# A change to a kernel

A Trainium2 kernel in raw Bass. Each change is traced through the code before it is run; then its result is given, and at the end why.

## The inputs

From the reference program:

~~~python
kernel_name = 'mk_adj_preln_d2_adj_r2_659172'
_drawn_inputs = setup_inputs
def setup_inputs(seed: int=0):
    np.random.seed(seed)
    _w = jnp.asarray
    def _rec_inputs():
        import jax
        import jax.numpy as jnp
        _gk = jax.random.key(seed)
        x = -0.0005207 + 1.001 * jax.random.normal(jax.random.fold_in(_gk, 1), (8192, 128), jnp.float32)
        _a = jax.random.bernoulli(jax.random.fold_in(_gk, 2), 0.00195312, (8192, 8192))
        _a = jnp.logical_or(_a, jnp.swapaxes(_a, -1, -2))
        _a = jnp.logical_or(_a, jnp.eye(8192, dtype=bool))
        _af = _a.astype(jnp.float32)
        adj = _af
        return (x, adj)
    x, adj = _rec_inputs()
    def _L0_gnn_setup():
        import jax, jax.numpy as jnp
        import numpy as np
        N = 4096
        D = 128
        ALPHA = 0.2
        NEG_INF = -9000000000000000.0
        key = jax.random.key(seed)
        k1, k2, k3, k4, k5, k6 = jax.random.split(key, 6)
        inputs = jax.random.normal(k1, (N, D), dtype=jnp.float32)
        adj = (jax.random.uniform(k2, (N, N)) < 32.0 / N).astype(jnp.float32)
        adj = jnp.maximum(adj, jnp.eye(N, dtype=jnp.float32))
        cmt_weight = jax.random.uniform(k3, (N, 1), dtype=jnp.float32)
        W = jax.random.normal(k4, (D, D), dtype=jnp.float32) * (1.0 / np.sqrt(D))
        a1 = jax.random.normal(k5, (D, 1), dtype=jnp.float32) * 0.1
        a2 = jax.random.normal(k6, (D, 1), dtype=jnp.float32) * 0.1
        return {'inputs': inputs, 'adj': adj, 'cmt_weight': cmt_weight, 'W': W, 'a1': a1, 'a2': a2}
    _L0_gnn_all = _L0_gnn_setup()
    _L0_gnn_in = {k: v for k, v in _L0_gnn_all.items() if k in ('cmt_weight', 'W', 'a1', 'a2')}
    del _L0_gnn_all
    def _L1_gnn_setup():
        import jax, jax.numpy as jnp
        import numpy as np
        N = 10000
        D = 128
        F = 128
        K = F // 8
        key = jax.random.key(seed)
        k1, k2, k3, k4, k5 = jax.random.split(key, 5)
        h = jax.random.normal(k1, (N, D), dtype=jnp.float32)
        adj = jax.random.uniform(k2, (N, N), dtype=jnp.float32)
        W1 = jax.random.normal(k3, (D, K), dtype=jnp.float32) * 0.05
        W2 = jax.random.normal(k4, (K, D, F), dtype=jnp.float32) * 0.05
        b = jax.random.normal(k5, (K, F), dtype=jnp.float32) * 0.05
        return {'h': h, 'adj': adj, 'W1': W1, 'W2': W2, 'b': b}
    _L1_gnn_all = _L1_gnn_setup()
    _L1_gnn_in = {k: v for k, v in _L1_gnn_all.items() if k in ('W1', 'W2', 'b')}
    del _L1_gnn_all
    return {'x': x, 'adj': adj, 'L0_gnn_cmt_weight': _L0_gnn_in['cmt_weight'], 'L0_gnn_W': _L0_gnn_in['W'], 'L0_gnn_a1': _L0_gnn_in['a1'], 'L0_gnn_a2': _L0_gnn_in['a2'], 'L1_gnn_W1': _L1_gnn_in['W1'], 'L1_gnn_W2': _L1_gnn_in['W2'], 'L1_gnn_b': _L1_gnn_in['b']}
def setup_inputs(seed=0):
    import zlib
    import numpy as np
    out = dict(_drawn_inputs(seed))
    spreads = {}
    factors = {'L0_gnn_a1': 6.427, 'L1_gnn_b': 6.357}
    for name, (base, spread) in spreads.items():
        noise = np.random.default_rng([zlib.crc32(name.encode()), seed]).standard_normal(out[name].shape)
        drawn = base * np.exp(spread * noise) if base else spread * noise
        out[name] = jnp.asarray(drawn.astype(out[name].dtype))
    for name, factor in factors.items():
        out[name] = (out[name] * factor).astype(out[name].dtype)
    return out
~~~

## The kernel

This version passes the check below. Parts that the changes do not touch are left out, as marked.

~~~python
from contextlib import ExitStack
import concourse.bass as bass
from concourse import mybir
FP32 = mybir.dt.float32
BF16 = mybir.dt.bfloat16
FP32R = mybir.dt.float32r
U8 = mybir.dt.uint8
U16 = mybir.dt.uint16
ALU = mybir.AluOpType
ACT = mybir.ActivationFunctionType
AX = mybir.AxisListType
EPS = 1e-5
SLOPE = 0.2
EDGE = 64.0
def build(nc, x, adj, W, a1, a2, W1, W2, b, out):
    N, D = x.shape
    K = W1.shape[1]
    P = 128
    T = 8
    BLK = P * T
    NB = N // BLK
    NT = NB * T
    C = T // 2
    HB = 512
    IT = NB // 2
    HT = T // 2
    assert NB == T and BLK == 2 * HB and D == P
    SQ = 32
    A = P // SQ
    COLS = BLK // A
    GR = SQ * T
    adj_v = adj.rearrange("(g r t) n -> g r t n", r=SQ, t=T)
    x_v = x.rearrange("(g r t) f -> g r t f", r=SQ, t=T)
    out_v = out.rearrange("(g r t) f -> g r t f", r=SQ, t=T)
    assert GR == COLS and IT * 2 * A == N // GR
    def group(ib, c):
        return ib // 2 * (2 * A) + ib % 2 + 2 * c
    zrow_d = nc.dram_tensor("zrow_d", [NT, P], FP32).ap()
# ... lines 39 to 45 stand in the diff
            return ctx.enter_context(nc.sbuf_tensor(name, shape, dt))
        def bank(name):
            return ctx.enter_context(nc.psum_tensor(name, [P, HB], FP32))
        def sem(name):
            return ctx.enter_context(nc.semaphore(name))
        adj_sb = sb("adj_sb", [P, A, HT * BLK])
        wh_mask = sb("wh_mask", [P, NT * (D + 2) + BLK * T // 2])
# ... lines 53 to 56 left out
        p_sb = sb("p_sb", [P, 4, BLK])
        prod = sb("prod", [P, K, D])
        zb = sb("zb", [P, 2, BLK])
        ut = sb("ut", [P, T, D + 1])
        small = sb("small", [P, HB + D])
# ... lines 62 to 64 left out
        ident = sb("ident", [P, P])
        zeros16 = sb("zeros16", [P, P], BF16)
        ones = sb("ones", [P, P])
        eps = sb("eps", [P, 1])
        xt = sb("xt", [P, T, D])
# ... lines 70 to 80 left out
        bcol = sb("bcol", [P, NT])
        qcol = sb("qcol", [P, NT])
        zcol = sb("zcol", [P, NT])
# ... lines 84 to 86 left out
        gmm = sb("gmm", [P, 2])
        shifts = sb("shifts", [P, 3])
        hsum = sb("hsum", [P, 2 * NB])
        hsum1 = sb("hsum1", [P, 1])
# ... lines 91 to 95 left out
        wh = whx[:, :, 0:D]
        fcol = whx[:, :, D:D + 2]
        w_sb = wx_sb[:, 0:D]
        wa = wx_sb[:, D:D + 2]
        m8 = wh_mask[:, NT * (D + 2):].bitcast(U8).rearrange("p (s c x) -> p s c x", s=2, c=A)
        m8_squares = wh_mask[:, NT * (D + 2):].rearrange("p (h c t s y) -> p h c t y s", h=2, c=A, t=T, s=SQ)
        mt_squares = mt[:, :, :, :].rearrange("p s c n -> p (s c n)").bitcast(FP32)\
            .rearrange("p (h y t c r) -> p h c t y r", h=2, y=2, t=T, c=A)
        mtb = mt[:, :, :, :].rearrange("p s c n -> p (s c n)").bitcast(U8)\
            .rearrange("p (s c n b) -> p s c n b", s=2, c=2, b=4)
# ... lines 106 to 116 stand in the diff
        rstd8 = p_sb[:, 3, NT * 9:NT * 10]
        adj_halves = adj_sb[:, :, :].rearrange("p c (t h n) -> p c t h n", t=T, h=2)
        masks = adj_sb[:, :, :].rearrange("p s n -> p (s n)").bitcast(U8)\
            .rearrange("p (s i c n b) -> p s i c n b", s=4, i=2, c=2, b=4)
        masks_w = adj_sb[:, :, :].rearrange("p s n -> p (s n)").bitcast(U16)\
            .rearrange("p (s i w) -> p s i w", s=4, i=2)
        keeps = p_sb[:, :, :].rearrange("p s (n f) -> p (s n) f", f=2 * D)
        yT = prod[:, :, :].rearrange("p k f -> p (k f)")
        outs = zb[:, :, :].rearrange("p s (n f) -> p (s n) f", f=D)
        mt_ps = [bank("mt_ps0"), bank("mt_ps1")]
        ot_ps = [bank("ot_ps0"), bank("ot_ps1"), bank("ot_ps2")]
        hw_ps = [bank("hw_ps0"), bank("hw_ps1")]
        u_ps = ot_ps[2]
        h_ps = bank("h_ps")
        zbf = zb[:, :, :].rearrange("p s n -> p (s n)")
        acc_ps = [*mt_ps, *ot_ps[0:2]]
        y_ps = [*hw_ps, u_ps, h_ps]
        ROW = D + 1
# ... lines 135 to 138 left out
        w2_in = sem("w2_in")
        x_in = [sem(f"x_in{i}") for i in range(NB)]
        consts = sem("consts")
        setup_pe = sem("setup_pe")
        setup_act = sem("setup_act")
        setup_dve = sem("setup_dve")
# ... lines 145 to 147 left out
        rstd8_done = sem("rstd8_done")
        xn8_done = sem("xn8_done")
        xnT_done = sem("xnT_done")
        hT_done = sem("hT_done")
# ... lines 152 to 159 stand in the diff
        adj_in = [sem(f"adj_in{c}") for c in range(A)]
        adj_cast = [[sem(f"adj_cast{h}{c}") for c in range(A)] for h in range(2)]
        squared = sem("squared")
        mt_stored = [sem("mt_stored0"), sem("mt_stored1")]
# ... lines 164 to 169 left out
        xt_in = sem("xt_in")
        u_read = sem("u_read")
        x1_step = sem("x1_step")
        mv_done = sem("mv_done")
# ... lines 174 to 186 left out
        msg_out = [sem("msg_out0"), sem("msg_out1")]
        keep_out = [sem("keep_out0"), sem("keep_out1")]
# ... lines 189 to 206 left out
        ORDER = (5, 0, 1, 2, 3, 4, 6, 7)
# ... lines 208 to 215 left out
        def ends_block(jg):
            return isinstance(jg, int) and jg == IT - 1
        def attention_loop(eng, turn, start_block=None, end_block=None, alone=False, loads=False):
            def one_block(ib, finish, last):
                if start_block:
                    start_block(ib, last)
                if alone or not finish:
                    turn(ib * IT, ib, 0, finish, False)
                ahead = 2 if loads and not finish else 1 if alone or not finish else 0
                behind = IT - 2 if loads and last else IT - 1
                if ahead == 2:
                    turn(ib * IT + 1, ib, 1, finish, False)
                with eng.Fori(ahead, behind) as jg:
                    turn(ib * IT + jg, ib, jg, finish, False)
                if behind == IT - 2:
                    turn(ib * IT + behind, ib, behind, finish, False)
                turn(ib * IT + IT - 1, ib, IT - 1, finish, last)
                if end_block:
                    end_block(ib)
            one_block(0, False, False)
            with eng.Fori(0, NB - 2) as before:
                one_block(before + 1, True, False)
            one_block(NB - 1, True, True)
        def load_quadrants(eng, ib, jg, c, quadrants):
            for a in quadrants:
                eng.dma_start(adj_sb[a * SQ:(a + 1) * SQ, c, :].rearrange("r (t n) -> r t n", n=2 * COLS),
                              adj_v[bass.ds(group(ib, c), 1), :, :, bass.ds(jg * 2 * BLK + a * 2 * COLS, 2 * COLS)]
# ... lines 243 to 266 stand in the diff
                sp.wait_ge(mt_stored[p], 16 * 2 * IT)
            def load_messages(s):
                o = ORDER[s]
                sp.dma_start(msgs[:, o * T:(o + 1) * T, :, :].rearrange("p n c f -> p (n c f)").bitcast(FP32),
                             msg_d[:, o * T:(o + 1) * T, :].rearrange("p n f -> p (n f)").bitcast(FP32))\
                  .then_inc(msgs_in[s], 16)
            def load_masks(ii, s):
                q = s % 4
                if isinstance(ii, int) and s >= 4:
                    sp.wait_ge(conv_dve, dve_count(True, (s - 3) * T - 1, 1))
                    sp.wait_ge(conv_act, act_count(True, (s - 3) * T - 1, 1))
                elif not isinstance(ii, int):
                    sp.wait_ge(conv_dve, first_dve + (ii - 1) * NT + (s - 3) * T)
                    sp.sem_inc(past_sp, 1)
                    done = act_count(True, (s + 5) * T - 1, 1) if s < 4 else first_act + (s - 3) * T
                    sp.wait_ge(conv_act, (ii - 1) * NT + done)
                    sp.sem_inc(past_sp, 1)
# ... lines 284 to 286 left out
            def load_kept(ii):
                sp.wait_ge(out_ready, ii * 4 + 4)
                sp.dma_start(keeps[:, :, :], keep_d[:, bass.ds(2 * T * ii, 2 * T), :]).then_inc(keeps_in, 16)
            for s in range(4):
                load_masks(0, s)
            sp.wait_ge(squared, A * NB * NB)
            sp.wait_ge(kept, (ORDER[0] + 1) * T + 2)
            load_messages(0)
            for p in range(2):
                sp.wait_ge(mt_stored[p], 16 * NB * IT)
            for r in range(4):
                sp.wait_ge(p_used[r], 4 * NB * IT)
            for s in range(1, NB - 1):
                sp.wait_ge(kept, (ORDER[s] + 1) * T + 2)
# ... lines 301 to 304 left out
            with sp.Fori(0, NB // 2 - 1) as before:
                for s in range(NB):
                    load_masks(before + 1, s)
                sp.wait_ge(kept, NT + 2)
                load_kept(before + 1)
        @block.gpsimd
        def _(pool):
            pool.sem_inc(prod_read, 1)
            pool.sem_inc(kept, 1)
            pool.memset(ident[:, :], 0.0).then_inc(consts, 1)
            pool.wait_ge(consts, 1)
            pool.affine_select(out=ident[:, :], in_=ident[:, :], compare_op=ALU.not_equal, fill=1.0, base=0,
                               pattern=[[-1, P]], channel_multiplier=1).then_inc(consts, 1)
            pool.memset(zeros16[:, :], 0.0).then_inc(consts, 1)
            pool.memset(ones[:, :], 1.0).then_inc(consts, 1)
            pool.memset(eps[:, :], EPS).then_inc(consts, 1)
            pool.dma_start(w_sb[:, :], W).then_inc(par_in, 16)
            pool.dma_start(a12[:, 0:1], a1).then_inc(par_in, 16)
            pool.dma_start(a12[:, 1:2], a2).then_inc(par_in, 16)
# ... lines 324 to 331 stand in the diff
                pool.wait_ge(keep_out[p], 16 * count)
                pool.sem_inc(kept, 1)
            def fold(m):
                for r, n in enumerate((8, 4, 2)):
                    if r:
                        pool.wait_ge(fold_step, 3 * m + r)
                    pool.tensor_tensor(prod[:, 0:n, :], prod[:, 0:n, :], prod[:, n:2 * n, :], ALU.add)\
                        .then_inc(fold_step, 1)
                pool.wait_ge(fold_step, 3 * m + 3)
                pool.tensor_tensor(msg32[:, :], prod[:, 0, :], prod[:, 1, :], ALU.add).then_inc(prod_read, 1)
            def finish_tile(p, u, m):
# ... lines 343 to 348 left out
                pool.sem_inc(past_pool, 1)
                pool.tensor_copy(high, msg32[:, :]).then_inc(cut_step, 1)
                pool.wait_ge(cut_step, 2 * m + 1)
                pool.tensor_tensor(low, msg32[:, :], high.bitcast(FP32), ALU.subtract).then_inc(cut_step, 1)
                pool.wait_ge(cut_step, 2 * m + 2)
                pool.sem_inc(past_pool, 1)
                pool.dma_start(msg_d[:, bass.ds(m, 1), :].bitcast(FP32), msg[:, p:p + 1, :].bitcast(FP32))\
                    .then_inc(msg_out[p], 16)
                pool.wait_ge(node_copied, 2 * m + 3)
                pool.wait_ge(xn_done, m + 1)
                pool.sem_inc(past_pool, 1)
                pool.dma_start(keep_d[:, bass.ds(m, 1), :], keep[:, p:p + 1, :]).then_inc(keep_out[p], 16)
# ... lines 361 to 381 left out
            for r in range(4):
                pool.wait_ge(p_used[r], 4 * NB * IT)
            for p in range(2):
                pool.wait_ge(mt_stored[p], 16 * NB * IT)
            pool.wait_ge(squared, A * NB * NB)
            for mi in range(T):
# ... lines 388 to 390 left out
                else:
                    pool.wait_ge(keep_out[1 - p], 16 * (u + 1))
                    pool.sem_inc(kept, 1)
# ... lines 394 to 399 left out
                pool.tensor_tensor(msgs[:, m, 1, :], msg32[:, :], msgs[:, m, 0, :].bitcast(FP32), ALU.subtract)\
                    .then_inc(cut_step, 1)
                pool.wait_ge(node_copied, 2 * m + 3)
                pool.wait_ge(xn_done, m + 1)
                pool.dma_start(keep_d[:, m:m + 1, :], keep[:, p:p + 1, :]).then_inc(keep_out[p], 16)
            pool.wait_ge(keep_out[1], 16 * (IT * NB + 1))
# ... lines 406 to 415 stand in the diff
            act.wait_ge(consts, 5)
            act.activation(std[:, :], eps[:, :], ACT.Sqrt)
            act.sem_inc(out_stored, 128)
            def deviation(i):
                act.wait_ge(mv8_done, i + 1)
                act.activation(std8[:, T * i:T * (i + 1)], mv8[:, T * i:T * (i + 1), 1], ACT.Sqrt, bias=eps[:, :])\
                   .then_inc(std8_done, 1)
            def relu_x(i):
                for g in range(2):
# ... lines 425 to 433 stand in the diff
                                   ot_ps[g][:, 0:(t1 - t0) * (D + 2)], ACT.Copy).then_inc(wh_copied, 1)
            def load_upper(i, c):
                if isinstance(i, int) and i >= NB * IT:
                    return
                act.wait_ge(adj_cast[1][c], i)
                load_quadrants(act, i // IT, i % IT, c, (2, 3))
            def cast(c, h, count, squared_before):
                act.wait_ge(adj_in[c], 16 * A * count)
                act.wait_ge(squared, squared_before)
                act.activation(m8[:, h, c, :].rearrange("p (t n) -> p t n", n=COLS), adj_halves[:, c, :, h, :],
                               ACT.Copy, scale=EDGE).then_inc(adj_cast[h][c], 1)
            deviation(0)
            act.wait_ge(setup_pe, 2)
            act.activation(tr_sb[:, :], u_ps[:, 0:D], ACT.Copy).then_inc(setup_act, 1)
            act.activation(w1T, u_ps[0:K, D:2 * D], ACT.Copy).then_inc(setup_act, 1)
            act.wait_ge(setup_pe, 4)
            act.activation(wa[:, :], h_ps[:, 0:2], ACT.Copy).then_inc(setup_act, 1)
            act.activation(wcat[:, K * D + K:], h_ps[:, D:2 * D], ACT.Copy).then_inc(setup_act, 1)
            deviation(1)
            relu_x(0)
            for i in range(NB):
                if i + 2 < NB:
                    deviation(i + 2)
# ... lines 457 to 474 stand in the diff
            act.activation(zT[:, :], h_ps[0:NT, D:D + P], ACT.Copy).then_inc(setup_act, 1)
            act.wait_ge(setup_act, 9)
            act.dma_start(zrow_d, zT[:, :]).then_inc(z_stored, 16)
            def relu_h(m):
                act.wait_ge(hps_done, m + 2)
                act.activation(hT[:, :], h_ps[:, 0:D], ACT.Relu).then_inc(h_done, 1)
            def finish_tile(k, p, u, m, t, pb, cast_ahead=None, relu_done=False):
                if k == 1:
                    act.wait_ge(mv_done, m + 2)
                    act.activation(std[:, :], mv[:, 1:2], ACT.Sqrt, bias=eps[:, :]).then_inc(std_done, 1)
# ... lines 485 to 487 left out
                if k == 2:
# ... lines 489 to 491 left out
                    act.activation(node[:, :], NODE, ACT.Copy).then_inc(node_copied, 1)
                    act.wait_ge(kept, m + 1)
                    act.activation(keep[:, p, D:2 * D], BIAS, ACT.Copy).then_inc(node_copied, 1)
                    act.wait_ge(node_copied, 2 * m + 3)
                    act.wait_ge(prod_read, m + 1)
                if k >= 2:
                    for g in ((0, 1) if k == 2 else (2, 3)):
                        act.wait_ge(hw_done, 4 * m + g + 1)
                        for j in range(4):
                            head = 4 * g + j
# ... lines 502 to 512 stand in the diff
                    act.wait_ge(den_read, ib)
                for h, (t0, t1) in enumerate(GROUPS):
                    if h < 2:
                        act.wait_ge(ot_done, 2 * ib + h + 1)
                    else:
                        act.wait_ge(p_used[3], 4 * IT * (ib + 1))
                    act.activation(ut[:, t0:t1, :].rearrange("p t f -> p (t f)"),
                                   ot_ps[h][:, 0:(t1 - t0) * ROW], ACT.Copy).then_inc(ot_copied, 1)
            def convert(ii, first, t):
                s, r = t // T, t % 2
                for ib in range(2):
                    if not on_dve(first, t, ib):
                        act.wait_ge(masks_in[s % 4], 16 * (ii * (NB // 4) + s // 4 + 1))
                        if not (first and t < 2):
                            act.wait_ge(conv_used[r][ib], ii * (NT // 2) + t // 2)
                        act.activation(mask32[:, r, ib, :], masks[:, s % 4, ib, t % T // 4, :, t % 4], ACT.Copy)\
                           .then_inc(conv_act, 1)
# ... lines 530 to 568 stand in the diff
                act.wait_ge(y_turned, 4 * ii + 4)
                act.activation(yT[:, 2 * ib * HB:(2 * ib + 1) * HB], acc_ps[2 * ib][:, :], ACT.Copy, scale=1.0 / EDGE)\
                   .then_inc(y_act, 1)
            def store_out(ii, h):
                act.wait_ge(out_ready, 4 * ii + 2 * h + 6)
                for c in range(A):
                    act.dma_start(out_v[bass.ds(ii * 2 * A + 2 * c + h, 1)].rearrange("g r t f -> (g r) t f"),
                                  outs[c * SQ:(c + 1) * SQ, h * T:(h + 1) * T, :]).then_inc(out_stored, 16)
# ... lines 577 to 603 left out
            for h in range(2):
                store_out(NB // 2 - 1, h)
            act.wait_ge(out_stored, 16 * A * NB + 128)
        @block.tensor
# ... lines 608 to 619 stand in the diff
            pe.wait_ge(setup_act, 2)
            pe.matmul(h_ps[:, 0:2], tr_sb[:, :], a12[:, :], start=True, stop=True).then_inc(setup_pe, 1)
# ... lines 622 to 628 stand in the diff
                    ins = pe.transpose(mt_ps[g][:, j * D:(j + 1) * D], xn8[:, i % 2, 4 * g + j, :], ident[:, :])
                ins.then_inc(xnT_done, 1)
            def project(i):
                for g, (t0, t1) in enumerate(GROUPS):
                    if i:
                        pe.wait_ge(wh_copied, 3 * (i - 1) + g + 1)
                    for t in range(t0, t1):
                        pe.wait_ge(hT_done, 2 * i + t // 4 + 1)
                        ins = pe.matmul(ot_ps[g][:, (t - t0) * (D + 2):(t - t0 + 1) * (D + 2)],
# ... lines 638 to 667 stand in the diff
            def finish_tile(k, m, pb):
                if k == 2:
                    pe.wait_ge(h_done, m + 1)
                    pe.matmul(h_ps[:, D:D + K + D], hT[:, :], wcat[:, K * D:], start=True, stop=True)\
                      .then_inc(node_done, 1)
                if k >= 2:
                    for g in ((0, 1) if k == 2 else (2, 3)):
                        pe.wait_ge(hw_scaled[g % 2], 2 * m + g // 2 + 1)
                        pe.matmul(hw_ps[g % 2][:, :], hT[:, :], wcat[:, g * HB:(g + 1) * HB], start=True, stop=True)\
                          .then_inc(hw_done, 1)
            def finish_turn_h(m):
# ... lines 679 to 685 stand in the diff
                m = 2 * (i - IT) + p
                if not finish:
                    pe.wait_ge(wh_scaled, n + 2)
                    pe.sem_inc(past_pe, 1)
                for k in range(C):
                    for b_ in range(2):
                        r = 2 * (k % 2) + b_
                        pe.wait_ge(p_ready, 2 * (C * n + k) + b_ + 1)
                        begin = isinstance(jg, int) and jg == 0 and p == 0 and k == 0 and b_ == 0
                        end = ends_block(jg) and p == 1 and k == C - 1 and b_ == 1
                        rows = whx[:, bass.ds((2 * jg + p) * T + 2 * k + b_, 1), 0:ROW].rearrange("p t f -> p (t f)")
                        for h, (t0, t1) in enumerate(GROUPS):
                            if begin and finish:
                                pe.sem_inc(past_pe, 1)
                                pe.wait_ge(ot_copied, 3 * ib - 2 + h)
                                pe.sem_inc(past_pe, 1)
                            for t in range(t0, t1):
                                ins = pe.matmul(ot_ps[h][:, (t - t0) * ROW:(t - t0 + 1) * ROW],
                                                p_sb[:, r, t * P:(t + 1) * P], rows, start=begin and t == t0, stop=end and t == t1 - 1)
                            if end and h < 2:
                                ins.then_inc(ot_done, 1)
                        ins.then_inc(p_used[r], 1)
                        if finish and k == 2 and b_ == 0:
                            finish_turn_h(m)
                    if finish:
                        finish_tile(k, m, ib - 1)
            def blocks(ib, finish, last):
                half_turn(ib, 0, 0, finish, False)
                with pe.Fori(0, IT - 1) as jg:
                    half_turn(ib, jg, 1, finish, False)
# ... lines 716 to 721 stand in the diff
            def turn_result(ii):
                pe.wait_ge(y_act, 2 * ii + 2)
                pe.wait_ge(y_dve, 2 * ii + 2)
                pe.wait_ge(out_ready, 4 * ii + 4)
                for g in range(4):
                    for j in range(4):
                        ins = pe.transpose(y_ps[g][:, j * P:(j + 1) * P],
                                           yT[:, (4 * g + j) * P:(4 * g + j + 1) * P], ident[:, :])
                    ins.then_inc(y_turned, 1)
            def gather(ii, first):
                for t in range(NT):
# ... lines 733 to 737 left out
                    for ib in range(2):
# ... lines 739 to 751 left out
                        pe.sem_inc(past_pe, 1)
                        for c in range(2):
                            for h in range(2):
                                ins = pe.matmul(acc_ps[2 * ib + h][:, :], msgs[:, ORDER[s] * T + t % T, c, :],
                                                mask32[:, r, ib, h * HB:(h + 1) * HB],
                                                start=t == 0 and c == 0, stop=t == NT - 1 and c == 1)
                        ins.then_inc(conv_used[r][ib], 1)
# ... lines 759 to 774 left out
        def _(dve):
            dve.sem_inc(mv_done, 1)
            dve.sem_inc(out_ready, 4)
            def statistics(i):
                dve.wait_ge(x_in[i], 16 * A)
                for n in range(T * i, T * (i + 1)):
                    ins = dve.bn_stats(stat8[:, n, :], wh[:, n, :])
                ins.then_inc(stats8, 1)
                dve.wait_ge(stats8, i + 1)
                for n in range(T * i, T * (i + 1)):
                    ins = dve.bn_aggr(mv8[:, n, :], stat8[:, n, :])
                ins.then_inc(mv8_done, 1)
            def norm(i):
                dve.wait_ge(std8_done, i + 1)
                dve.reciprocal(rstd8[:, T * i:T * (i + 1)], std8[:, T * i:T * (i + 1)]).then_inc(rstd8_done, 1)
# ... lines 790 to 810 stand in the diff
            dve.tensor_reduce(ext[:, 1:2], fcol[:, :, 1], AX.X, ALU.min).then_inc(setup_dve, 1)
            dve.wait_ge(setup_dve, 3)
            dve.tensor_scalar(ext[:, 1:2], ext[:, 1:2], -1.0, None, ALU.mult).then_inc(setup_dve, 1)
            dve.wait_ge(setup_pe, 5)
            dve.tensor_reduce(ext2[:, :], h_ps[0:2, 0:P], AX.X, ALU.max).then_inc(setup_dve, 1)
            dve.wait_ge(setup_dve, 5)
            dve.tensor_scalar(extd[:, :], ident[0:2, 0:2], ext2[:, 0:1], None, ALU.mult).then_inc(setup_dve, 1)
            dve.wait_ge(setup_pe, 6)
            dve.tensor_copy(gmm[:, :], h_ps[:, HB // 2:HB // 2 + 2]).then_inc(setup_dve, 1)
            dve.wait_ge(setup_dve, 7)
# ... lines 821 to 843 stand in the diff
                    dve.wait_ge(den_read, pb + 1)
                    dve.scalar_tensor_tensor(att[:, :], whsum[:, :], empty[:, bass.ds(t, 1)],
                                             ut[:, bass.ds(t, 1), 0:D].rearrange("p t f -> p (t f)"),
                                             ALU.mult, ALU.add).then_inc(u_read, 1)
                elif k == 1:
                    dve.wait_ge(u_read, m + 1)
                    dve.tensor_scalar(att[:, :], att[:, :], rden[:, bass.ds(t, 1)], 0.0, ALU.mult, ALU.max)\
                       .then_inc(x1_step, 1)
                    dve.wait_ge(x1_step, 3 * m + 1)
                    dve.wait_ge(xt_in, 16 * A * (pb + 1))
# ... lines 854 to 859 left out
                    dve.sem_inc(past_dve, 1)
                    dve.bn_aggr(mv[:, :], stat[:, :]).then_inc(mv_done, 1)
# ... lines 862 to 868 left out
            def weigh(n, i, ib, p, k, b_, tile):
                r = 2 * (k % 2) + b_
                dve.wait_ge(p_used[r], 4 * i + 2 * p + k // 2)
                dve.scalar_tensor_tensor(p_sb[:, r, :], zbf[:, bass.ds((ib % 2) * BLK, BLK)],
                                         qcol[:, bass.ds(tile + b_, 1)], mtb[:, p, k // 2, :, 2 * (k % 2) + b_],
                                         ALU.max, ALU.mult).then_inc(p_ready, 1)
            def turn(i, ib, jg, finish, last):
                for p in range(2):
                    n = 2 * i + p
                    u = i - IT
                    for k in range(C):
                        tile = (2 * jg + p) * T + 2 * k
                        if k == 0:
                            dve.wait_ge(squared, A * n + A)
                        weighed = p == 0 and k < 2 and isinstance(jg, int) and jg == 0
                        if not weighed:
                            weigh(n, i, ib, p, k, 0, tile)
                        if finish and k < 3:
                            finish_tile(k, p, u, 2 * u + p, 2 * jg + p, ib - 1)
                        if not weighed:
                            weigh(n, i, ib, p, k, 1, tile)
                        if not finish and k == 1 and not (ends_block(jg) and p == 1):
                            scale_rows(n + 1)
                        if not (last and p == 1):
                            dve.wait_ge(adj_cast[1 - p][k], i + 1 + p)
                            if k == 0 and not (isinstance(i, int) and i == 0 and p == 0):
                                dve.sem_inc(past_dve, 1)
                                dve.wait_ge(mt_stored[1 - p], 16 * (i + p))
                            turn_squares(1 - p, k)
            def start_weights(ib):
                if isinstance(ib, int) and ib == 0:
                    dve.wait_ge(z0_copied, 2)
# ... lines 901 to 936 left out
            def add_rows(ii, g):
                rows = outs[:, 4 * g:4 * g + 4, :]
# ... lines 939 to 990 left out
~~~

## The check

Each version is built for the chip and then run in the instruction-level simulator with its race detector on. The run must end, and the outputs must be finite and agree with the reference within bounds. A version can fail by a data race, a semaphore race, a deadlock, NaN or inf, wrong values, a read of memory that it has not written, or a refusal by the build. The simulator fills memory that was never written with NaN and refuses most reads of bytes that still belong to an earlier tile.

## Change 1, to the kernel above

~~~diff
--- before.py
+++ after.py
@@ -39,7 +39,7 @@
     maskT_d = nc.dram_tensor("maskT_d", [NB, NB, P, C * BLK], U16).ap()
     msg_d = nc.dram_tensor("msg_d", [P, NT, 2 * D], FP32R).ap()
     keep_d = nc.dram_tensor("keep_d", [P, NT, 2 * D], FP32).ap()
-    credit_d = nc.dram_tensor("credit_d", [1, P], FP32).ap()
+    credit_d = nc.dram_tensor("credit_d", [2, P], FP32).ap()
     ctx = ExitStack()
     with ctx:
         def sb(name, shape, dt=FP32):
@@ -106,11 +106,13 @@
         tr_sb = small[:, 0:D]
         hrep = small[:, D:2 * D]
         zT = small[0:NT, 2 * D:3 * D]
-        b_sb = small[0:K, 3 * D:4 * D]
-        w1T = small[0:K, HB:HB + D]
+        f1rep = small[:, HB:HB + D]
+        b_sb = small[0:K, D:2 * D]
+        w1T = small[0:K, 3 * D:4 * D]
         xn8 = p_sb[:, 0:2, :].rearrange("p s (t f) -> p s t f", f=D)
         hT4 = zb[:, :, :].rearrange("p s (g n) -> p s g n", g=2)
-        zdiag = prod[:, 0:T, :]
+        zrow = p_sb[:, 2, :]
+        PART = 5
         stat8 = p_sb[:, 3, 0:NT * 6].rearrange("p (t s) -> p t s", s=6)
         mv8 = p_sb[:, 3, NT * 6:NT * 8].rearrange("p (t s) -> p t s", s=2)
         std8 = p_sb[:, 3, NT * 8:NT * 9]
@@ -152,8 +154,10 @@
         wh_done = sem("wh_done")
         wh_copied = sem("wh_copied")
         wh_scaled = sem("wh_scaled")
-        diag_done = sem("diag_done")
-        z0_done = sem("z0_done")
+        xn8_pool = sem("xn8_pool")
+        f1rep_done = sem("f1rep_done")
+        f1_done = sem("f1_done")
+        zrow_done = sem("zrow_done")
         z0_copied = sem("z0_copied")
         z_stored = sem("z_stored")
         zb_in = sem("zb_in")
@@ -243,24 +247,35 @@
                               .rearrange("g r t n -> (g r) t n")).then_inc(adj_in[c], 16)
         @block.sync
         def _(sp):
-            def load_adj(i, ib, jg, c):
-                alone = isinstance(i, int) and i * A + c < A + 2
-                load_quadrants(sp, ib, jg, c, (0, 2, 1, 3) if alone else (0, 1))
-            for i in range(NB):
-                for c in range(HT // 2):
+            def load_x(i):
+                for c in range(A):
                     sp.dma_start(wh[c * SQ:(c + 1) * SQ, i * T:(i + 1) * T, :], x_v[group(i, c)])\
                       .then_inc(x_in[i], 16)
+            def load_xt(pb):
+                sp.wait_ge(mv_done, T * pb + 1)
+                for c in range(A):
+                    sp.dma_start(xt[c * SQ:(c + 1) * SQ, :, :], x_v[bass.ds(group(pb, c), 1)]
+                                 .rearrange("g r t f -> (g r) t f")).then_inc(xt_in, 16)
+            for i in range(NB):
+                load_x(i)
             for c in range(A):
-                load_adj(0, 0, 0, c)
+                load_quadrants(sp, 0, 0, c, (0, 1))
+            def turn(i, ib, jg, rows=False):
+                for c in range(A):
+                    sp.wait_ge(adj_cast[1][c], i)
+                    load_quadrants(sp, ib, jg, c, (0, 1))
+                    if rows and c == 2:
+                        load_xt(ib - 1)
+            def turns(ib, first, rows=False):
+                for jg in range(first, IT):
+                    turn(ib * IT + jg, ib, jg, rows and jg == 1)
+            turns(0, 1)
             sp.dma_start(wcat[:, 0:K * D].rearrange("c (k f) -> c k f", f=D),
                          W2.rearrange("k c f -> c k f")).then_inc(w2_in, 16)
-            def turn(i, ib, jg, finish, last):
-                if isinstance(i, int) and i == 0:
-                    return
-                for c in range(A):
-                    sp.wait_ge(adj_cast[1][c], i)
-                    load_adj(i, ib, jg, c)
-            attention_loop(sp, turn, loads=True)
+            turns(1, 0)
+            with sp.Fori(0, NB - 2) as before:
+                turns(before + 2, 0, True)
+            load_xt(NB - 1)
             for c in range(A):
                 sp.wait_ge(adj_cast[1][c], NB * IT)
             for p in range(2):
@@ -324,8 +339,33 @@
             pool.dma_start(b_sb[:, :], b).then_inc(par_in, 16)
             pool.dma_start(wcat[:, K * D:K * D + K], W1).then_inc(par_in, 16)
             pool.wait_ge(consts, 4)
+            for r, stored in enumerate((msg_out[1], keep_out[1])):
+                pool.dma_start(credit_d[r:r + 1, :], ones[0:1, :]).then_inc(stored, 16)
+            pool.sem_inc(xt_in, 16 * A - 1)
+            pool.wait_ge(x_in[0], 16 * A)
+            pool.tensor_copy(xt[:, :, :], wh[:, 0:T, :]).then_inc(xt_in, 1)
+            def norm(i):
+                pool.wait_ge(rstd8_done, i + 1)
+                if i >= 2:
+                    pool.wait_ge(xnT_done, 2 * (i - 1))
+                for t in range(PART, T):
+                    n = T * i + t
+                    ins = pool.tensor_scalar(xn8[:, i % 2, t, :], wh[:, n, :], mv8[:, n, 0:1], rstd8[:, n:n + 1],
+                                             ALU.subtract, ALU.mult)
+                ins.then_inc(xn8_pool, 1)
+            def cast(c, h):
+                pool.wait_ge(adj_in[c], 16 * A)
+                pool.tensor_scalar(m8[:, h, c, :].rearrange("p (t n) -> p t n", n=COLS), adj_halves[:, c, :, h, :],
+                                   EDGE, None, ALU.mult).then_inc(adj_cast[h][c], 1)
+            norm(0)
+            pool.wait_ge(setup_act, 3)
+            pool.tensor_scalar(f1rep, ones[:, :], wa[:, 0:1], None, ALU.mult).then_inc(f1rep_done, 1)
+            for i in range(1, NB):
+                norm(i)
+                if i >= NB - 3:
+                    cast(*((0, 0), (0, 1), (1, 0))[i - NB + 3])
+            cast(1, 1)
             for stored in (msg_out[1], keep_out[1]):
-                pool.dma_start(credit_d, ones[0:1, :]).then_inc(stored, 16)
                 pool.wait_ge(stored, 16)
             def confirm(p, count):
                 pool.wait_ge(msg_out[p], 16 * count)
@@ -406,10 +446,8 @@
             pool.sem_inc(kept, 1)
         @block.scalar
         def _(act):
-            for i in range(NB):
-                for c in range(HT // 2, A):
-                    act.dma_start(wh[c * SQ:(c + 1) * SQ, i * T:(i + 1) * T, :], x_v[group(i, c)])\
-                       .then_inc(x_in[i], 16)
+            for c in range(A):
+                load_quadrants(act, 0, 0, c, (2, 3))
             act.sem_inc(node_copied, 1)
             act.sem_inc(hw_scaled[0], 1)
             act.sem_inc(hw_scaled[1], 1)
@@ -425,9 +463,13 @@
                     act.wait_ge(xnT_done, 2 * i + g + 1)
                     if i >= 2:
                         act.wait_ge(wh_done, 3 * (i - 2) + 2 + g)
+                    if i == 2:
+                        act.wait_ge(f1_done, g + 1)
                     act.activation(hT4[:, i % 2, g, :], mt_ps[g][:, :], ACT.Relu,
                                    accum_out=hsum[:, 2 * i + g:2 * i + g + 1]).then_inc(hT_done, 1)
             def take_wh(i):
+                if i == 0:
+                    act.wait_ge(xt_in, 16 * A)
                 for g, (t0, t1) in enumerate(GROUPS):
                     act.wait_ge(wh_done, 3 * i + g + 1)
                     act.activation(whx[:, T * i + t0:T * i + t1, :].rearrange("p t f -> p (t f)"),
@@ -457,18 +499,25 @@
                 if i + 1 < NB:
                     relu_x(i + 1)
                 take_wh(i)
-                if i >= 2:
-                    cast(*((0, 0), (0, 1), (1, 0), (2, 0), (3, 0), (1, 1))[i - 2], 1, 0)
+                if i == NB - 2:
+                    cast(2, 0, 1, 0)
+            cast(3, 0, 1, 0)
             act.activation(std[:, :], eps[:, :], ACT.Exp)
-            act.wait_ge(setup_dve, 13)
-            act.activation(zcol[:, :], zcol[:, :], ACT.Exp, scale=1.0 - SLOPE).then_inc(setup_act, 1)
+            act.wait_ge(setup_dve, 10)
+            act.activation(bcol[:, :], fcol[:, :, 1], ACT.Exp, bias=shifts[:, 0:1]).then_inc(setup_act, 1)
             act.activation(qcol[:, :], fcol[:, :, 1], ACT.Exp, bias=shifts[:, 1:2], scale=SLOPE - 1.0)\
                .then_inc(setup_act, 1)
-            act.activation(bcol[:, :], fcol[:, :, 1], ACT.Exp, bias=shifts[:, 0:1]).then_inc(setup_act, 1)
             for h in range(2):
-                act.wait_ge(z0_done, h + 1)
-                act.activation(zbf[:, h * HB:(h + 1) * HB], hw_ps[h][:, :], ACT.Copy).then_inc(z0_copied, 1)
+                act.wait_ge(zrow_done, h + 1)
+                act.activation(zbf[:, h * HB:(h + 1) * HB], zrow[:, h * HB:(h + 1) * HB], ACT.Exp, scale=1.0 - SLOPE)\
+                   .then_inc(z0_copied, 1)
+            act.wait_ge(setup_dve, 12)
+            act.activation(zcol[:, :], zcol[:, :], ACT.Exp, scale=1.0 - SLOPE).then_inc(setup_act, 1)
+            load_upper(1, 0)
+            load_upper(1, 1)
             cast(2, 1, 1, 0)
+            load_upper(1, 2)
+            cast(3, 1, 1, 0)
             act.activation(std[:, :], eps[:, :], ACT.Sqrt)
             act.wait_ge(setup_pe, 8)
             act.activation(whsum[:, :], h_ps[:, 0:D], ACT.Copy).then_inc(setup_act, 1)
@@ -502,11 +551,6 @@
                             ins = act.activation(prod[:, head, :], hw_ps[g % 2][:, j * D:(j + 1) * D], ACT.Copy,
                                                  scale=node[:, head:head + 1])
                         ins.then_inc(hw_scaled[g % 2], 1)
-            def load_xt(pb):
-                act.wait_ge(mv_done, T * pb + 1)
-                for c in range(A):
-                    act.dma_start(xt[c * SQ:(c + 1) * SQ, :, :], x_v[bass.ds(group(pb, c), 1)]
-                                  .rearrange("g r t f -> (g r) t f")).then_inc(xt_in, 16)
             def copy_sums(ib):
                 if not (isinstance(ib, int) and ib == 0):
                     act.wait_ge(u_read, T * ib)
@@ -530,39 +574,34 @@
             def turn(i, ib, jg, finish, last):
                 for p in range(2):
                     n = 2 * i + p
-                    sums_wait = not finish and ends_block(jg) and p == 1
+                    ends = ends_block(jg) and p == 1
+                    sums_wait = ends and not finish
                     for k in range(C):
-                        if k == 2:
+                        if k == 1:
+                            load_upper(i + 1 + p, 3 - 2 * p)
+                        if k == 3 and not sums_wait:
                             load_upper(i + 2, 2 * p)
-                        if k == 3 and not sums_wait:
-                            load_upper(i + 2, 2 * p + 1)
                         if k == 0:
                             act.wait_ge(squared, A * n + A)
                             act.dma_start(maskT_d[bass.ds(2 * jg + p, 1), bass.ds(ib, 1), :, :]
                                           .rearrange("s i p w -> (s i p) w"),
                                           mt[:, p, :, :].rearrange("p c n -> p (c n)")).then_inc(mt_stored[p], 16)
-                        if ends_block(jg) and p == 1 and k == 2:
-                            load_xt(ib)
-                        if ends_block(jg) and p == 1 and k == 3:
+                        if ends and k == 3:
                             if last:
                                 convert(0, True, 0)
                             copy_sums(ib)
+                            if sums_wait:
+                                load_upper(i + 2, 2 * p)
                         ahead = None if last else lambda: cast(2 * p + 1, 0, i + 2, 2 * A * i + 2 * p + 2)
                         if finish:
                             u = i - IT
                             finish_tile(k, p, u, 2 * u + p, 2 * jg + p, ib - 1, ahead)
                         elif k == 2 and ahead:
                             ahead()
-                        if isinstance(i, int) and i == 0 and p == 0 and k == 0:
-                            cast(3, 1, 1, 0)
-                            for c in range(2, A):
-                                load_upper(1, c)
                         if k < 2 and not last:
                             cast(2 * p, k, i + 2, A * (2 * i + k) + 2 * p + 1)
                         if k == (3 if sums_wait else 2) and not last:
                             cast(2 * p + 1, 1, i + 2, A * (2 * i + 1) + 2 * p + 2)
-                        if k == 3 and sums_wait:
-                            load_upper(i + 2, 2 * p + 1)
             attention_loop(act, turn, loads=True)
             def take_bank(ii, ib):
                 act.wait_ge(conv_used[1][ib], (ii + 1) * (NT // 2))
@@ -608,12 +647,12 @@
         def _(pe):
             pe.sem_inc(hps_done, 1)
             pe.sem_inc(y_turned, 4)
-            def idle_run(count):
+            def idle_run(count, spare):
                 for _ in range(count):
-                    pe.matmul(hw_ps[0][:, :], zeros16[:, :], zeros16[:, :].unsqueeze(1).to_broadcast([P, 4, P]),
+                    pe.matmul(spare[:, :], zeros16[:, :], zeros16[:, :].unsqueeze(1).to_broadcast([P, 4, P]),
                               start=True, stop=True)
-            pe.wait_ge(consts, 5)
-            idle_run(24)
+            pe.wait_ge(consts, 4)
+            idle_run(16, hw_ps[0])
             pe.wait_ge(par_in, 80)
             pe.transpose(u_ps[:, 0:D], w_sb[:, :], ident[:, :]).then_inc(setup_pe, 1)
             pe.transpose(u_ps[0:K, D:2 * D], wcat[:, K * D:K * D + K], ident[:, :]).then_inc(setup_pe, 1)
@@ -622,7 +661,9 @@
             pe.matmul(h_ps[:, D:2 * D], w1T, b_sb[:, :], start=True, stop=True).then_inc(setup_pe, 1)
             pe.wait_ge(setup_act, 4)
             def turn_x(i, g):
-                pe.wait_ge(xn8_done, i + 1)
+                pe.wait_ge(xn8_done, 2 * i + g + 1)
+                if g:
+                    pe.wait_ge(xn8_pool, i + 1)
                 if i:
                     pe.wait_ge(hT_done, 2 * (i - 1) + g + 1)
                 for j in range(4):
@@ -638,30 +679,31 @@
                                         hT4[:, i % 2, t // 4, t % 4 * P:(t % 4 + 1) * P], wx_sb[:, :], start=True, stop=True)
                         if t == t1 - 1:
                             ins.then_inc(wh_done, 1)
-            idle_run(20)
+            idle_run(4, h_ps)
             for g in range(2):
                 turn_x(0, g)
-            idle_run(4)
+            idle_run(4, h_ps)
             for i in range(NB):
                 if i + 1 < NB:
                     for g in range(2):
                         turn_x(i + 1, g)
                 project(i)
-                if i < NB - 1:
-                    idle_run(4)
+                if i == 0:
+                    pe.wait_ge(f1rep_done, 1)
+                    for g in range(2):
+                        pe.matmul(hw_ps[g][:, :], f1rep, hT4[:, 0, g, :], start=True, stop=True).then_inc(f1_done, 1)
+                elif i < NB - 1:
+                    idle_run(4, h_ps)
             pe.wait_ge(hT_done, 2 * NB)
-            idle_run(6)
+            idle_run(6, mt_ps[0])
             pe.wait_ge(setup_dve, 4)
             pe.transpose(h_ps[0:2, 0:P], ext[:, :], ident[:, :]).then_inc(setup_pe, 1)
-            idle_run(4)
+            idle_run(2, mt_ps[0])
             pe.wait_ge(setup_dve, 6)
             pe.matmul(h_ps[:, HB // 2:HB // 2 + 2], ones[0:2, :], extd[:, :], start=True, stop=True)\
               .then_inc(setup_pe, 1)
-            idle_run(9)
-            for h in range(2):
-                pe.wait_ge(diag_done, h + 1)
-                pe.matmul(hw_ps[h][:, :], ones[:, :], zdiag[:, 4 * h:4 * h + 4, :].rearrange("p t f -> p (t f)"),
-                          start=True, stop=True).then_inc(z0_done, 1)
+            idle_run(6, mt_ps[0])
+            pe.wait_ge(setup_act, 7)
             pe.wait_ge(setup_dve, 13)
             pe.matmul(h_ps[:, 0:D], hrep[:, :], w_sb[:, :], start=True, stop=True).then_inc(setup_pe, 1)
             pe.transpose(h_ps[0:NT, D:D + P], zcol[:, :], ident[:, :]).then_inc(setup_pe, 1)
@@ -679,7 +721,6 @@
                 pe.wait_ge(xn_done, m + 1)
                 pe.wait_ge(node_copied, 2 * m + 1)
                 pe.transpose(h_ps[:, 0:D], xn[:, :], ident[:, :]).then_inc(hps_done, 1)
-            pe.wait_ge(w2_in, 16)
             def half_turn(ib, jg, p, finish, last):
                 i = ib * IT + jg
                 n = 2 * i + p
@@ -716,6 +757,7 @@
                     half_turn(ib, jg + 1, 0, finish, False)
                 half_turn(ib, IT - 1, 1, finish, last)
             blocks(0, False, False)
+            pe.wait_ge(w2_in, 16)
             with pe.Fori(0, NB - 2) as before:
                 blocks(before + 1, True, False)
             blocks(NB - 1, True, True)
@@ -790,21 +832,26 @@
                 dve.wait_ge(rstd8_done, i + 1)
                 if i >= 2:
                     dve.wait_ge(xnT_done, 2 * (i - 1))
-                for t in range(T):
+                for t in range(PART):
                     n = T * i + t
                     ins = dve.tensor_scalar(xn8[:, i % 2, t, :], wh[:, n, :], mv8[:, n, 0:1], rstd8[:, n:n + 1],
                                             ALU.subtract, ALU.mult)
-                ins.then_inc(xn8_done, 1)
+                    if t >= 3:
+                        ins.then_inc(xn8_done, 1)
             statistics(0)
-            for i in range(NB):
+            norm(0)
+            statistics(1)
+            for i in range(1, NB):
                 if i + 1 < NB:
                     statistics(i + 1)
                 norm(i)
             def turn_squares(p, c):
                 dve.transpose(mt_squares[:, p, c, :, :, :], m8_squares[:, p, c, :, :, :]).then_inc(squared, 1)
-            for c in range(A):
+            def first_squares(c):
                 dve.wait_ge(adj_cast[0][c], 1)
                 turn_squares(0, c)
+            for c in range(2):
+                first_squares(c)
             dve.wait_ge(wh_copied, 3 * NB)
             dve.sem_inc(setup_dve, 1)
             dve.tensor_reduce(ext[:, 0:1], fcol[:, :, 1], AX.X, ALU.max).then_inc(setup_dve, 1)
@@ -821,23 +868,25 @@
             dve.tensor_scalar(shifts[:, 0:1], gmm[:, 0:1], -1.0, None, ALU.mult).then_inc(setup_dve, 1)
             dve.tensor_scalar(shifts[:, 1:2], gmm[:, 0:1], 1.0 - SLOPE, None, ALU.mult).then_inc(setup_dve, 1)
             dve.tensor_tensor(shifts[:, 2:3], gmm[:, 0:1], gmm[:, 1:2], ALU.add).then_inc(setup_dve, 1)
-            dve.tensor_reduce(hsum1[:, :], hsum[:, :], AX.X, ALU.add).then_inc(setup_dve, 1)
-            dve.wait_ge(setup_dve, 11)
-            dve.tensor_scalar(zcol[:, :], fcol[:, :, 0], gmm[:, 0:1], shifts[:, 2:3], ALU.add, ALU.min)\
-               .then_inc(setup_dve, 1)
-            dve.tensor_scalar(hrep[:, :], ones[:, :], hsum1[:, :], None, ALU.mult).then_inc(setup_dve, 1)
-            dve.wait_ge(setup_act, 5)
+            dve.wait_ge(setup_dve, 10)
             for h in range(2):
-                dve.tensor_tensor(zdiag[:, 4 * h:4 * h + 4, :], ident[:, :].unsqueeze(1).to_broadcast([P, 4, P]),
-                                  zcol[:, 4 * h:4 * h + 4].unsqueeze(2).to_broadcast([P, 4, P]), ALU.mult)\
-                   .then_inc(diag_done, 1)
+                dve.wait_ge(f1_done, h + 1)
+                dve.tensor_scalar(zrow[:, h * HB:(h + 1) * HB], hw_ps[h][:, :], gmm[:, 0:1], shifts[:, 2:3],
+                                  ALU.add, ALU.min).then_inc(zrow_done, 1)
             def scale_rows(n):
                 rows = wh[:, bass.ds(n * T, T), :]
                 dve.tensor_tensor(rows, rows, bcol[:, bass.ds(n * T, T)].unsqueeze(2).to_broadcast([P, T, D]),
                                   ALU.mult).then_inc(wh_scaled, 1)
-            dve.wait_ge(setup_act, 7)
+            dve.wait_ge(setup_act, 5)
             dve.tensor_copy(whx[:, :, D], bcol[:, :]).then_inc(wh_scaled, 1)
             scale_rows(0)
+            dve.tensor_reduce(hsum1[:, :], hsum[:, :], AX.X, ALU.add).then_inc(setup_dve, 1)
+            dve.tensor_scalar(zcol[:, :], fcol[:, :, 0], gmm[:, 0:1], shifts[:, 2:3], ALU.add, ALU.min)\
+               .then_inc(setup_dve, 1)
+            dve.wait_ge(setup_dve, 12)
+            dve.tensor_scalar(hrep[:, :], ones[:, :], hsum1[:, :], None, ALU.mult).then_inc(setup_dve, 1)
+            for c in range(2, A):
+                first_squares(c)
             def finish_tile(k, p, u, m, t, pb):
                 x1 = keep[:, p, 0:D]
                 if k == 0:
~~~

### Trace

1. Hunks in order.
- `credit_d` gets two rows. `b_sb` and `w1T` are re-placed in `small`, and `f1rep` is added there; `zdiag` gives way to `zrow = p_sb[:, 2, :]`; `PART = 5`.
- New semaphores: `xn8_pool`, `f1rep_done`, `f1_done`, `zrow_done`.
- SP takes all x loads, adj quadrants 0 and 1 in unrolled turns, and `load_xt`.
- Pool: early credits, a copy into `xt`, part of `norm`, `f1rep`, four first casts.
- ACT: quadrants 2 and 3 of load 0, a new setup order, shifted `load_upper`.
- PE: idle runs on other banks, f1 matmuls into `hw_ps`, `w2_in` wait moved.
- DVE: five tiles of `norm`, split first squares, `zrow` from PSUM, `hsum1`/`zcol`/`hrep` moved behind `scale_rows(0)`.

2. `small` is 640 columns wide: `tr_sb` 0-127, `hrep` and `b_sb` 128-255, `zT` 256-383, `w1T` 384-511, `f1rep` 512-639. Does `hrep` destroy `b_sb`? `b_sb` is last read by the matmul that makes `setup_pe` 4, and DVE has passed `dve.wait_ge(setup_pe, 6)` before it writes `hrep`. Closed.

3. `xt` for block 0. Pool adds 16*4-1 = 63, then `pool.tensor_copy(xt[:, :, :], wh[:, 0:T, :])` adds 1, giving 64. ACT's `take_wh(0)` waits for 64 before overwriting `wh` block 0. DVE's wait for pb=0 is 64, for pb=1 it is 128. SP's loop gives `load_xt(1)` to `load_xt(6)`, then `load_xt(7)`. Each waits `mv_done` at 8*pb+1, after the last use of the previous block. The counts agree.

4. Can SP stall the turns at `load_xt`? For ib=2, jg=1, i=9: SP waits `adj_cast[1][2] >= 9`, met in turn 7, p=1, k=1. Then it waits for `mv_done` 9, met by DVE in turn 7, p=1, k=1. The pending load (slot 3, load 9) is needed only by the casts with count 10, in turn 8. No cycle.

5. `load_upper` coverage. The preamble loads (1,0), (1,1), (1,2). Turn 0 issues (1,3), (2,0), (2,1), (2,2); turn 1 issues (2,3), (3,0) and so on. Turn 30 issues (31,3); the rest return at 32. Slot 1 of load i+2 needs `adj_cast[1][1] >= i+2`, made at turn i, p=0, k=2, before p=1, k=1. Load 0 has four quadrants: SP (0,1) and ACT (2,3), so 64. Complete.

6. `norm` is split: DVE tiles 0-4 increment `xn8_done` at t=3 and t=4, two per block. PE waits 2i+1 for g=0, and 2i+2 plus `xn8_pool` i+1 for g=1. That covers tiles 0-3 and 4-7. `statistics(1)` now follows `norm(0)`, and ACT's `deviation(1)` waits for it while PE does not depend on it; no cycle.

7. f1 path: `f1rep` repeats `wa[:, 0:1]` in 128 columns, so the product with `hT4[:, 0, g, :]` is f1 of block 0 on every partition. ACT overwrites that `hT4` half at i=2 after `f1_done` g+1. `zrow` reads `hw_ps[h]` after `f1_done`; idle runs now use `h_ps` or `mt_ps[0]`. `mt_ps[0]` is used only after `hT_done` 16, and `h_ps` only after `setup_act` 4. The banks stay apart.

8. `setup_dve` by hand: sem_inc 1, reduces 2 and 3, negation 4, `ext2` 5, `extd` 6, `gmm` 7, shifts 8-10, `hsum1` 11, `zcol` 12, `hrep` 13. ACT waits 10 for the shifts and 12 for `zcol`; PE waits 13. `setup_act`: 4 early, `bcol` 5, `qcol` 6, `zcol` 7, `whsum` 8, `zT` 9. PE's wait for 7 covers the transpose of `zcol`. The counts hold.

9. Moved read: what does `zcol` read in the new order? DVE now runs
`dve.tensor_copy(whx[:, :, D], bcol[:, :]).then_inc(wh_scaled, 1)`, `scale_rows(0)`, `hsum1`, then
`dve.tensor_scalar(zcol[:, :], fcol[:, :, 0], gmm[:, 0:1], shifts[:, 2:3], ...)`.
The names are `fcol = whx[:, :, D:D + 2]`, so `fcol[:, :, 0]` is exactly `whx[:, :, D]`, all 64 columns. Before the change `zcol` came first, and the copy waited for `setup_act` 7. Now the copy destroys f1 before `zcol` reads it.

10. Is that read ordered after the copy? The copy's increment goes to `wh_scaled`, which DVE does not wait on here. `scale_rows(0)` adds to the same semaphore. `hsum1` has no wait, nor does `zcol`; the next wait, `dve.wait_ge(setup_dve, 12)`, comes after. The Trainium skill's VectorE page says the drain between operations does not make a same-engine read after write safe, and that a semaphore is needed in general, although one intervening operation removed staleness in the measured case. The code itself puts a wait at each comparable pair: `setup_dve` 3 between a reduce and its negation, 7 between `gmm` and the shifts, 12 between `hsum1` and `hrep` with `zcol` between them. The copy to `zcol` pair has none, so it is an unordered write and read on 64 columns of every partition.

11. Consequence in values: in program order `zcol` would be exp(0.8*min(bcol + gmax, ...)) in place of f1's value. It goes by `zT` to `zrow_d`, the f1 rows of the later blocks. f1 has a spread of several units with `a1` scaled by 6.427, so attention would be plainly wrong even with a benign ordering.

12. Remaining: `whsum` and `w2_in` moves. The w2 load precedes `turns(1, 0)` on SP, and PE waits before its first finishing block, with all of block 0 in between. `zrow` in `p_sb[:, 2, :]` is read by ACT before `z0_copied` 2, on which DVE's first weights wait. No further fault.

13. Weighing: one place breaks, with two faces. The missing wait between the copy into `whx[:, :, D]` and the read of `fcol[:, :, 0]` is met during setup on every schedule; the wrong values would only show at the output. The forecast is a data race reported first, with wrong values as the alternative should the detector count VectorE's own order as enough.

Verdict before the run: it fails with a data race (chance of passing: 4 in 100).

### Result

The version failed with a data race.

~~~text
RaceCondition: Single-core race (core 0)
READ(wh_mask) without proper synchronization with prior op WRITE(wh_mask) which is DVE instruction #190, but this READ is only synchronized with DVE instructions through #187.
Prior Instruction I-7461 : DVE TensorCopy wait:S[setup_act]>=5 out=[dt.float32@wh_mask_set+128:[[12416, 128], [130, 64]]] in=[dt.float32@bcol_set:[[64, 128], [1, 64]]]  update:S[wh_scaled]++1
Current Instruction I-7464 : DVE TensorScalarPtr out=[dt.float32@zcol_set:[[64, 128], [1, 64]]] in=[dt.float32@wh_mask_set+128:[[12416, 128], [130, 64]], dt.float32@gmm_set:[[2, 128], [1, 1]], dt.float32@shifts_set+2:[[3, 128], [1, 1]]] op0=AluOpType.add reverse0=False op1=AluOpType.min reverse1=False apply_transpose=False is_tensor_scalar_addr=False is_scalar_tensor_tensor=False is_tensor_tensor_scan=False negate_second_output=False  update:S[setup_dve]++1
~~~

## Trying a fix

Step 9 found the misplaced read and step 10 the missing order: I-7461 is the copy of `bcol` into `whx[:, :, D]`, DVE #190, and I-7464 is the `zcol` read of `fcol[:, :, 0]`, ordered only through #187. The read must come first, since waiting afterwards would read `bcol`.

~~~diff
--- before.py
+++ after.py
@@ -878,10 +878,11 @@
                 dve.tensor_tensor(rows, rows, bcol[:, bass.ds(n * T, T)].unsqueeze(2).to_broadcast([P, T, D]),
                                   ALU.mult).then_inc(wh_scaled, 1)
+            dve.tensor_scalar(zcol[:, :], fcol[:, :, 0], gmm[:, 0:1], shifts[:, 2:3], ALU.add, ALU.min)\
+               .then_inc(setup_dve, 1)
             dve.wait_ge(setup_act, 5)
+            dve.wait_ge(setup_dve, 11)
             dve.tensor_copy(whx[:, :, D], bcol[:, :]).then_inc(wh_scaled, 1)
             scale_rows(0)
             dve.tensor_reduce(hsum1[:, :], hsum[:, :], AX.X, ALU.add).then_inc(setup_dve, 1)
-            dve.tensor_scalar(zcol[:, :], fcol[:, :, 0], gmm[:, 0:1], shifts[:, 2:3], ALU.add, ALU.min)\
-               .then_inc(setup_dve, 1)
             dve.wait_ge(setup_dve, 12)
             dve.tensor_scalar(hrep[:, :], ones[:, :], hsum1[:, :], None, ALU.mult).then_inc(setup_dve, 1)
~~~

`zcol` now reads f1 after the wait for `setup_dve` 10, and the copy waits for `setup_dve` 11, so the read is finished before the overwrite. `zcol` becomes 11, `hsum1` 12 and `hrep` 13, so ACT's wait for 12 and PE's wait for 13 still cover their operands. ACT's `bcol` needs only 10, so no cycle arises. The remaining risk is another fault elsewhere in this large change that the first one hid. Chance of passing: 83 in 100.

The patched version passed the check.

The pass confirms that `zcol`, moved before the copy, together with the copy's wait for `setup_dve` 11, ends the race, and that counts 11 to 13 still serve their waits; it was not run on a chip. The patch cures the fault and keeps the rest of the change. `bcol`'s copy now waits for `zcol`. No run tested `dve.wait_ge(setup_dve, 11)` alone. ACT's wait for 12 is wider than needed, since it now also takes in `hsum1`.

## Why change 1 failed

The deciding rule is that DVE's own order does not protect a read after a write; it is in the message and on the Trainium skill's VectorE page. In the kernel before the change, `zcol` stood first and the copy waited for `setup_act` 7, which includes ACT's exponential of `zcol` (then increment 5).

A chip would be harmed (not run): that page measured staleness gone with one intervening operation and two stand here, so `zcol` would likely be built from `bcol` instead of f1.

The trace in hindsight. Steps 9 and 10 decided it. Step 7 is false in "idle runs now use `h_ps` or `mt_ps[0]`": `idle_run(16, hw_ps[0])` still writes `hw_ps[0]`; it precedes the f1 matmuls on the PE queue, so no harm follows. Step 6 is false in "PE does not depend on it": `relu_x(0)` stands behind `deviation(1)` on ACT and gives the `hT_done` that `turn_x(1, 0)` waits for. Its conclusion of no cycle stands, because neither `norm(0)` nor `statistics(1)` waits for PE. Step 12 is false in "with all of block 0 in between": SP issues the w2 load after `turns(0, 1)`, whose last wait, `adj_cast[1][3]` at 3, is met only by ACT's cast in turn 1, p=1. So the load starts inside block 0, and it is the wait for `w2_in` that makes PE's read safe. The lines of `whsum` themselves also did not move; its operand `hrep` did. The result settles the doubt in step 13 whether DVE's own order would satisfy the detector: it does not. Step 11's route of `zrow_d` to the later blocks rests partly on left-out lines, and its wrong values were not seen in a run. The patched version has neither face of the fault, and its pass showed no second one behind it.

To carry over. When setup work is moved behind an in-place overwrite, look up every view that names the overwritten column and check that its last read comes first, and that a wait (or, on its own engine, an explicit drain) orders it before the overwrite, as `dve.wait_ge(setup_dve, 11)` does here. On VectorE, an overwrite and a later read in the same queue need that wait too.
